# A change to a kernel

A Trainium2 kernel in raw Bass. Each change is traced through the code before it is run; then its result is given, and at the end why.

## The inputs

From the reference program:

~~~python
kernel_name = 'mk_rec_standalone_d1_rec_r8_469b24'
~~~

The reference program's inputs, by name, type and shape:

~~~text
r_dense: float32 [2048, 13]
r_sparse: int32 [2048, 26]
L0_rec_embed_tables: float32 [26, 12500, 32]
L0_rec_att_w_w: float32 [32, 8]
L0_rec_att_w_b: float32 [8]
L0_rec_att_d_w: float32 [8, 1]
L0_rec_att_d_b: float32 [1]
L0_rec_fin_w: float32 [45, 1]
L0_rec_fin_b: float32 [1]
~~~

## The kernel

This version passes the check below. Parts that the changes do not touch are left out, as marked.

~~~python
from contextlib import ExitStack
import concourse.bass as bass
from concourse import mybir
P = 128
G = 4
COL_TILES = 4
PAIRS_C = 4
PAIRS_G = COL_TILES * PAIRS_C
TILE = P // COL_TILES
GROUPS_B = 8
ROWS_G = P // GROUPS_B
PAIRS_B = GROUPS_B * PAIRS_G
RING = 4
HIDDEN = 6
BATCH = 4
ROWS_SP = 32
SP_FIELD = 24
TILES_SP = (1, 2, 2, 1)
PLACED = 2
SP_PLACE = 21
SP_FIRST = 13
LOOK = (3, 9, 15, 19)
CHUNKS = 7
CHUNK_ROWS = 14
PART_ROWS = CHUNKS * CHUNK_ROWS
CHUNK_DT = mybir.dt.float16
PARTS = 2
HALVES = (slice(0, 4), slice(4, 7))
TILE_FIELDS = (1, 2, 4, 5, 6, 8, 9, 10, 11, 13, 14, 16, 18, 20, 22)
TILE_FIELDS_LAST = tuple(range(1, 13))
ONEHOTS = 3
CHUNK_BLOCKS = 4
CHUNK_FIELDS = {0: 1, 1: 6, 2: 11, 3: 17}
ROW_FIELDS = {0: 2, 1: 8, 2: 13, 3: 19}
ROW_DT = mybir.dt.bfloat16
FAR = -2.0 ** 127
SPLIT_FIELD = {2: 4, 3: 8}
DMA_SCRATCH = 8192
DIRECT_LAST = 21
FINALS_HOME_FIELD, LATE_EXP_FIELD, LATE_SUMS_FIELD = 2, 3, 5
FIRST_FIELDS = 13
def layout(n_fields, n_dense):
    at, cols = 0, {}
    for name, width in (("offset", n_fields), ("w", TILE), ("fin", GROUPS_B * TILE), ("d", 2 * TILE), ("bias_a", 1),
                        ("bias_s", 1), ("dense_w", n_dense), ("fin_b", 1), ("ident", P),
                        ("look_chunk", CHUNKS), ("look_row", CHUNK_ROWS), ("row_here", 1)):
        cols[name] = slice(at, at + width)
        at += width
    return cols, at
def attention_fm(nc, dense, sparse, tables, params, look_index, sp_index, chunk_numbers, row_numbers, out):
    f32, i32, f32r = mybir.dt.float32, mybir.dt.int32, mybir.dt.float32r
    ALU, ACT, AX = mybir.AluOpType, mybir.ActivationFunctionType, mybir.AxisListType
    B, F = sparse.shape
    assert P * CHUNKS <= 2 ** 11
    V, D = tables.shape[1:]
    N_DENSE = dense.shape[1]
    T = B // P
    QUADS = T // G
    PAIRS = F * (F - 1) // 2
    GROUPS = -(-PAIRS // PAIRS_G)
    BANKS = -(-GROUPS // GROUPS_B)
    FULL = BANKS - 1
    LAST = PAIRS - (GROUPS - 1) * PAIRS_G
    LAST_C = -(-LAST // COL_TILES)
    EARLY_PAIRS = FULL * PAIRS_B
    END_GROUPS = GROUPS - FULL * GROUPS_B
    WIDTH = (GROUPS - 1) * PAIRS_G + LAST_C * COL_TILES
    COPIES = F - 1
    LOOKS = len(LOOK)
    assert P * PART_ROWS >= V and P * PART_ROWS - V <= V and LOOK[-1] < F - 1 and CHUNK_ROWS * D <= PAIRS_C * P
    TILES_Q = LOOKS * G
    TILES = QUADS * TILES_Q
    assert len(TILE_FIELDS) + 1 == TILES_Q and len(TILE_FIELDS_LAST) == TILES_Q - G and CHUNK_BLOCKS == LOOKS
    def place_of(tile):
        return tile // TILES_Q, tile % TILES_Q // G, tile % G
    def tiles_beside(q, f):
        if f == 0:
            return list(range(G)) if q == 0 else []
        at = G + q * TILES_Q
        fields = TILE_FIELDS + (F,) if q < QUADS - 1 else TILE_FIELDS_LAST
        return [at + k for k, beside in enumerate(fields) if beside == f and at + k < TILES]
    for q in range(QUADS):
        for f in range(1, F):
            for tile in tiles_beside(q, f):
                of, n, g = place_of(tile)
                assert f + 1 < LOOK[n] if of == q else of == q + 1 and LOOK[n] < f
    SHARED_LAST = next(f for f in range(F) if f * (f + 1) // 2 >= (GROUPS_B + 1) * PAIRS_G) - 3
    look_bank, shared_through = [], []
    for q in range(QUADS):
        for f in range(F + 1):
            for tile in tiles_beside(q, f):
                look_bank.append(1 if f <= SHARED_LAST and look_bank and look_bank[-1] == 0 else 0)
        shared_through.append(max(tile for tile in range(len(look_bank)) if look_bank[tile]) + 1)
    def taken_before(tile):
        return max([t + 1 for t in range(tile) if look_bank[t] == look_bank[tile]], default=0)
    def gathers_of(f):
        if f in LOOK:
            return 0
        return G - PLACED if f == SP_FIELD else G
    PLACED_COLS = slice((G - PLACED) * D, G * D)
    assert FIRST_FIELDS <= SP_FIRST < SP_PLACE < SP_FIELD and len(TILES_SP) == QUADS and max(TILES_SP) <= PLACED
    assert SP_FIELD not in LOOK
    assert G * D == P and B % (P * G) == 0 and RING < GROUPS and 1 < END_GROUPS
    pieces = []
    for f in range(F):
        a, end = f * (f - 1) // 2, f * (f + 1) // 2
        while a < end:
            b = min(end, (a // PAIRS_G + 1) * PAIRS_G)
            pieces.append((f, a, b))
            a = b
    PIECES = len(pieces)
    def pieces_before_field(f):
        return sum(1 for piece in pieces if piece[0] < f)
    def pieces_through_group(g):
        return sum(1 for piece in pieces if piece[1] < (g + 1) * PAIRS_G)
    def groups_of(f):
        first, end = f * (f - 1) // 2 // PAIRS_G, f * (f + 1) // 2 // PAIRS_G
        return list(range(first, GROUPS if f == F - 1 else end)) if f else []
    batch_ends = [gr for gr in range(GROUPS) if gr == GROUPS - 1 or
                  gr % BATCH == BATCH - 1 and gr < FULL * GROUPS_B or
                  gr == GROUPS - 4]
    assert groups_of(F - 1) == [GROUPS - 3, GROUPS - 2, GROUPS - 1] and groups_of(F - 2) == [GROUPS - 4]
    BATCHES = len(batch_ends)
    def batches_through_group(gr):
        return 1 + sum(1 for end in batch_ends if end < gr)
    def place(gr):
        return gr % BATCH * 2 + gr % GROUPS_B // BATCH
    EARLY_FIELD = 1 + next(f for f in range(F) if FULL * GROUPS_B in groups_of(f))
    assert EARLY_FIELD < F - 1
    def pairs_c(gr):
        return PAIRS_C if gr < GROUPS - 1 else LAST_C
    def turned_by_dve(q, f):
        return f == F - 1 or q == QUADS - 1 and f >= DIRECT_LAST
    copies = [(q, f) for q in range(QUADS) for f in range(1, F) if not turned_by_dve(q, f)]
    cols, _ = layout(F, N_DENSE)
    ctx = ExitStack()
    with ctx:
        def sb(name, shape, dt=f32):
            return ctx.enter_context(nc.sbuf_tensor(name, shape, dt))
        def psum(name, shape):
            return ctx.enter_context(nc.psum_tensor(name, shape, f32))
        def sem(name):
            return ctx.enter_context(nc.semaphore(name))
        par = sb("par", [P, params.shape[1]])
        ids = sb("ids", [P, T, F], i32)
        clamped = sb("clamped", [P, T, F])
        rows_first = sb("rows_first", [P, G, FIRST_FIELDS], i32)
        rows = sb("rows", [P, T, F], i32)
        emb = sb("emb", [P, F, G * D])
        emb_placed = sb("emb_placed", [P, QUADS, PLACED * D])
        sp_ids = sb("sp_ids", [T, P], i32)
        sp_rows = sb("sp_rows", [T, P], i32)
        look_parts = sb("look_parts", [P, LOOKS, CHUNKS, PARTS, CHUNK_ROWS * D], f32r)
        index = sb("index", [QUADS * LOOKS * G, P], i32)
        index_chunk = sb("index_chunk", [QUADS * LOOKS * G, P], CHUNK_DT)
        spread = sb("spread", [QUADS * LOOKS * G, G], CHUNK_DT)
        chunk_of = sb("chunk_of", [P, CHUNK_BLOCKS, G * P], CHUNK_DT)
        index_row = sb("index_row", [QUADS * LOOKS * G, P], ROW_DT)
        row_hot = sb("row_hot", [CHUNK_ROWS, CHUNK_BLOCKS, G * P], ROW_DT)
        far = sb("far", [CHUNK_ROWS, CHUNK_ROWS, D], ROW_DT)
        onehot = sb("onehot", [P, ONEHOTS, CHUNKS, P], f32r)
        emb_t = sb("emb_t", [P, COPIES, P])
        ring = sb("ring", [P, RING, PAIRS_C, COL_TILES, P])
        hidden = sb("hidden", [P, HIDDEN, PAIRS_C * P])
        shared = sb("shared", [P, 2 * PAIRS_C * P + 2 * G * WIDTH])
# ... lines 166 to 168 left out
        raw_group = {0: 2, 1: 0, 2: 2}
        raw = [ring[:, raw_group[n]:raw_group[n] + 2].rearrange("p r c j b -> p (r c j b)")[:, 0:PART_ROWS * D]
               if n in raw_group else shared[:, 0:PART_ROWS * D] for n in range(LOOKS)]
        raw = [cut.rearrange("p (c x) -> p c x", c=CHUNKS) for cut in raw]
        expd = score[:, :, 0:PAIRS]
        wrap, moved = (score[:].rearrange("p g e -> p (g e)")[:, i * T * F:(i + 1) * T * F].rearrange(
            "p (t f) -> p t f", f=F) for i in range(2))
        index_clamped, index_wrap, index_part = (
            final[0:QUADS * LOOKS * G].rearrange("p g e -> p (g e)")[:, G * P + i * P:G * P + (i + 1) * P] for i in range(3))
        sp_clamped, sp_wrap = (score[0:T].rearrange("p g e -> p (g e)")[:, i * P:(i + 1) * P] for i in range(2))
        neg_max = sb("neg_max", [P, G])
# ... lines 180 to 196 left out
        prob = sb("prob", [P, T])
        turned = [psum(f"turned{i}", [P, PAIRS_C, P]) for i in range(2)]
        first = [psum(f"first{i}", [P, PAIRS_C * P]) for i in range(2)]
        sums_s = psum("sums_s", [P, PAIRS_C * P])
        sums_f = psum("sums_f", [P, PAIRS_C * P])
        back = psum("back", [P, PAIRS_C, P])
        back_end = first[1][:].rearrange("p (c b) -> p c b", b=P)
        assert GROUPS % 2 == 1
        looked_own = psum("looked_own", [P, PAIRS_C * P])
        looked_rows = [bank[:, 0:CHUNK_ROWS * D] for bank in (looked_own[:], back[:].rearrange("p c b -> p (c b)"))]
        chunk_first = first[0][:, 0:G * P]
        raw_copy = [bank[:, 0:CHUNK_ROWS * D] for bank in (sums_s, first[1])]
        chunk_here = [turned[i][:, 2, 0:CHUNKS] for i in range(2)]
        ids_first_in = sem("ids_first_in")
        ids_in = sem("ids_in")
        offsets_in = sem("offsets_in")
        par_in = sem("par_in")
        feats_in = sem("feats_in")
        rows_steps = sem("rows_steps")
        rows_first_ready = sem("rows_first_ready")
        rows_ready = sem("rows_ready")
        sp_ids_in = sem("sp_ids_in")
        sp_steps = sem("sp_steps")
        sp_rows_ready = sem("sp_rows_ready")
        sp_gathered = [sem(f"sp_gathered{i}") for i in range(sum(TILES_SP))]
        placed_gathered = sem("placed_gathered")
        placed = sem("placed")
        gathered = [sem(f"gathered{f}") for f in range(F)]
        transposed = sem("transposed")
        turned_made = sem("turned_made")
        look_table_in = [sem(f"look_table_in{n}") for n in range(len(LOOK))]
        look_table_first_in = sem("look_table_first_in")
        look_raw_copied = sem("look_raw_copied")
        look_high_made = [sem(f"look_high_made{n}") for n in range(len(LOOK))]
        look_low_made = [sem(f"look_low_made{n}") for n in range(len(LOOK))]
        spread_made = sem("spread_made")
        chunk_first_spread = sem("chunk_first_spread")
        index_in = sem("index_in")
        index_steps = sem("index_steps")
        index_chunk_made = sem("index_chunk_made")
        chunk_numbers_home = sem("chunk_numbers_home")
        chunk_of_first_in = sem("chunk_of_first_in")
        chunk_of_in = [sem(f"chunk_of_in{i}") for i in range(CHUNK_BLOCKS)]
        chunk_here_made = sem("chunk_here_made")
        index_row_made = sem("index_row_made")
        row_numbers_home = sem("row_numbers_home")
        rows_of_first_in = sem("rows_of_first_in")
        rows_of_in = [sem(f"rows_of_in{i}") for i in range(CHUNK_BLOCKS)]
# ... lines 245 to 248 left out
        look_taken = sem("look_taken")
        pieces_done = sem("pieces_done")
        first_done = sem("first_done")
        relu_done = sem("relu_done")
        scores_done = sem("scores_done")
        finals_done = sem("finals_done")
        second_s_done = sem("second_s_done")
        second_f_done = sem("second_f_done")
# ... lines 257 to 281 left out
        def scores_in_bank(places):
            return back[:].rearrange("p c (e g j) -> p e g c j", g=G, j=COL_TILES)[:, places]
        def finals_in_bank(places, bank):
            return bank.rearrange("p c (j e g) -> p e g c j", e=GROUPS_B, g=G)[:, places]
        every = slice(0, GROUPS_B)
        end_whole = slice(0, GROUPS_B, 2)
        end_last = slice(place(GROUPS - 1), place(GROUPS - 1) + 1)
        assert END_GROUPS == BATCH + 1
        def pairs_of(tile, gr, n):
            cut = tile[:, :, gr * PAIRS_G:(gr + n) * PAIRS_G]
            return cut.rearrange("p g (e c j) -> p e g c j", c=PAIRS_C, j=COL_TILES)
        def chunk_numbers_of(block, n=1):
            rows = chunk_numbers[block:block + n].rearrange("k x -> (k x)").unsqueeze(0)
            return rows.broadcast_to((P, n * G * P))
        def row_numbers_of(block, n=1):
            rows = row_numbers[block:block + n].rearrange("k x -> (k x)").unsqueeze(0)
            return rows.broadcast_to((CHUNK_ROWS, n * G * P))
        def ends_early_bank(q, gr):
            return q == QUADS - 1 and gr == FULL * GROUPS_B - 1
        block = ctx.enter_context(nc.Block())
        @block.sync
        def _(sp):
            by_tile = sparse.rearrange("(p t) f -> p t f", t=T)
            sp.dma_start(ids[:, 0:G], by_tile[:, 0:G]).then_inc(ids_first_in, 16)
            sp.dma_start(ids[:, G:], by_tile[:, G:]).then_inc(ids_in, 16)
            sp.dma_start(index[:], look_index).then_inc(index_in, 16)
            sp.dma_start(sp_ids[:], sp_index).then_inc(sp_ids_in, 16)
            stacked = tables.rearrange("f v d -> (f v) d")
            def load_table(n):
                rows_n = stacked[LOOK[n] * V:LOOK[n] * V + P * PART_ROWS].rearrange(
                    "(p c i) d -> p c (i d)", p=P, c=CHUNKS)
                if n == 0:
                    sp.dma_start(raw[n][:, HALVES[0]], rows_n[:, HALVES[0]]).then_inc(look_table_first_in, 16)
                    sp.dma_start(raw[n][:, HALVES[1]], rows_n[:, HALVES[1]]).then_inc(look_table_in[n], 16)
                else:
                    sp.dma_start(raw[n], rows_n).then_inc(look_table_in[n], 16)
# ... lines 318 to 321 left out
            for q in range(QUADS):
                for i in range(PLACED - TILES_SP[q], PLACED):
                    t = q * G + G - PLACED + i
                    for p in range(0, P, ROWS_SP):
# ... lines 326 to 335 left out
                        for k in range(ROWS_SP):
                            sp.dma_start(emb_placed[p + k:p + k + 1, q, i * D:(i + 1) * D],
                                         stacked[bass.ds(at[k], 1), :]).then_inc(sp_gathered[tiles], 16)
                    tiles += 1
            sp.wait_ge(prob_done, 1)
# ... lines 341 to 343 left out
        def _(pool):
            stacked = tables.rearrange("f v d -> (f v) d")
            pool.wait_ge(rows_first_ready, 1)
            for q in range(QUADS):
                for f in range(F):
# ... lines 349 to 360 left out
                    for g in range(gathers_of(f)):
                        if q == 0 and f < FIRST_FIELDS:
                            row, at = rows_first[:, g, f:f + 1], f * V * D
                        else:
                            row, at = rows[:, q * G + g, f:f + 1], 0
                        pool.indirect_dma_start(
                            emb[:, f, g * D:(g + 1) * D], None, stacked, bass.IndirectOffsetOnAxis(ap=row, axis=0),
                            element_offset=at,
                        ).then_inc(gathered[f], 16)
        @block.tensor
        def _(pe):
# ... lines 372 to 378 left out
            for g in range(G):
                row = spread[:, g:g + 1].broadcast_to((QUADS * LOOKS * G, P))
                mm = nc.tensor.matmul(chunk_first[:, g * P:(g + 1) * P], row, index_chunk[:], start=True, stop=True)
            mm.then_inc(chunk_first_spread, 1)
            for q in range(QUADS):
                def look_up(tile):
# ... lines 385 to 390 left out
                    for k in range(PARTS):
                        for c in range(CHUNKS):
                            if of == 0 and g == 0 and k == 0 and c in (HALVES[0].start, HALVES[1].start):
                                pe.wait_ge(look_high_made[n], 1 if c == 0 else 2)
                            if of == 0 and g == 0 and k == 1:
                                pe.wait_ge(look_low_made[n], c + 1)
# ... lines 397 to 399 left out
                        pe.wait_ge(row_hot_made, of * LOOKS + n + 1)
                    if tile == 0:
                        pe.wait_ge(far_made, 1)
                    mm = nc.tensor.matmul(looked_rows[look_bank[tile]], row_hot[:, n, g * P:(g + 1) * P],
                                          far[:].rearrange("k i d -> k (i d)"), start=False, stop=True)
                    mm.then_inc(looked, 1)
                def beside(f):
                    for tile in tiles_beside(q, f):
                        look_up(tile)
                def first_products(gr):
                    pe.wait_ge(pieces_done, q * PIECES + pieces_through_group(gr))
                    if gr >= 2:
                        pe.wait_ge(relu_done, q * GROUPS + (gr - 1))
                    if gr == 1 and q:
                        pe.wait_ge(final_done, q * BANKS)
                    n = pairs_c(gr)
                    for j in range(COL_TILES):
                        mm = nc.tensor.matmul(first[gr % 2][j * TILE:(j + 1) * TILE, 0:n * P], w,
                                              ring[:, gr % RING, 0:n, j, :], start=True, stop=True)
                    mm.then_inc(first_done, 1)
                def final_products(gr):
                    n, e = gr // GROUPS_B, gr % GROUPS_B
                    if e == 0 and n:
                        pe.wait_ge(second_f_done, q * FULL + n)
                    row = fin[:, place(gr), :]
                    for j in range(COL_TILES):
                        mm = nc.tensor.matmul(sums_f[j * TILE:(j + 1) * TILE, 0:pairs_c(gr) * P], row,
                                              ring[:, gr % RING, 0:pairs_c(gr), j, :], start=e == 0,
                                              stop=e == GROUPS_B - 1 or gr >= GROUPS - 2, skip_group_check=True)
                    mm.then_inc(finals_done, 1)
                def score_products(batch):
                    first_gr, end = batch_ends[batch - 1] + 1 if batch else 0, batch_ends[batch]
                    n = first_gr // GROUPS_B
                    pe.wait_ge(relu_done, q * GROUPS + (end + 1))
                    if first_gr % GROUPS_B == 0 and n:
                        pe.wait_ge(second_s_done, q * BANKS + n)
                    for gr in range(first_gr, end + 1):
                        tile, half = place(gr) // 2, place(gr) % 2
                        cut = slice(0, pairs_c(gr) * P)
                        mm = nc.tensor.matmul(sums_s[tile * TILE:(tile + 1) * TILE, cut], d_sel[:, half, :],
                                              hidden[:, gr % HIDDEN, cut], start=half == 0,
                                              stop=half == 1 or gr >= FULL * GROUPS_B, skip_group_check=True)
                    mm.then_inc(scores_done, 1)
                def finals_back(n):
                    if n < FULL:
                        pe.wait_ge(second_f_done, q * FULL + (n + 1))
                        if n:
                            pe.wait_ge(score_done, q * FULL + n)
                        else:
                            pe.wait_ge(look_taken, shared_through[q])
                    else:
                        pe.wait_ge(second_f_end_done, q + 1)
                    home = back if n < FULL else back_end
                    for c in range(PAIRS_C):
                        mm = nc.tensor.transpose(home[:, c, :], second_f[:, c * P:(c + 1) * P], ident)
                    mm.then_inc(back_f_done, 1)
                def scores_back(n):
                    pe.wait_ge(second_s_done, q * BANKS + (n + 1))
                    if n < FULL:
                        pe.wait_ge(final_done, q * BANKS + (n + 1))
                    for c in range(PAIRS_C):
                        mm = nc.tensor.transpose(back[:, c, :], second_s[:, c * P:(c + 1) * P], ident)
                    mm.then_inc(back_s_done, 1)
                beside(0)
                for f in range(1, F - 1):
                    done = groups_of(f)
                    for gr in done:
                        if gr == done[-1]:
                            beside(f)
                        first_products(gr)
                        turns = gr and gr % GROUPS_B == 0 and not ends_early_bank(q, gr - 1)
                        if turns:
                            finals_back(gr // GROUPS_B - 1)
                        if gr - 1 in batch_ends and not ends_early_bank(q, gr - 1):
                            score_products(batch_ends.index(gr - 1))
                        final_products(gr)
                        if turns:
                            scores_back(gr // GROUPS_B - 1)
                        if ends_early_bank(q, gr):
                            score_products(batch_ends.index(gr))
                            finals_back(FULL - 1)
                            scores_back(FULL - 1)
                    if not done:
                        beside(f)
                score_products(BATCHES - 2)
                first_products(GROUPS - 3)
                final_products(GROUPS - 3)
                first_products(GROUPS - 2)
                first_products(GROUPS - 1)
                final_products(GROUPS - 2)
                score_products(BATCHES - 1)
                final_products(GROUPS - 1)
# ... lines 492 to 495 left out
        def _(act):
# ... lines 497 to 506 left out
            def make_high(n, part):
                act.wait_ge(look_table_first_in if n == 0 and part == 0 else look_table_in[n], 16)
                nc.scalar.activation(look_parts[:, n, HALVES[part], 0, :], raw[n][:, HALVES[part]], ACT.Copy
                                     ).then_inc(look_high_made[n], 1)
            def copy_raw(n):
                for c in range(CHUNKS):
                    copy = n * CHUNKS + c
                    if copy >= 2:
                        act.wait_ge(look_low_made[(copy - 2) // CHUNKS], (copy - 2) % CHUNKS + 1)
                    nc.scalar.activation(raw_copy[copy % 2], raw[n][:, c], ACT.Copy).then_inc(look_raw_copied, 1)
            make_high(0, 0)
            make_high(0, 1)
# ... lines 519 to 529 left out
            for q in range(QUADS):
                def relu_group(gr):
                    act.wait_ge(first_done, q * GROUPS + (gr + 1))
                    if gr >= HIDDEN:
                        act.wait_ge(scores_done, q * BATCHES + batches_through_group(gr - HIDDEN))
                    cut = slice(0, pairs_c(gr) * P)
                    nc.scalar.activation(hidden[:, gr % HIDDEN, cut], first[gr % 2][:, cut], ACT.Relu,
                                         bias=par[:, cols["bias_a"]]).then_inc(relu_done, 1)
                def copy_finals(n):
                    act.wait_ge(finals_done, q * GROUPS + (n + 1) * GROUPS_B)
                    if n:
                        act.wait_ge(back_f_done, q * BANKS + n)
                    nc.scalar.activation(second_f[:], sums_f[:], ACT.Copy).then_inc(second_f_done, 1)
                def copy_scores(n):
                    act.wait_ge(scores_done, q * BATCHES + batches_through_group(min((n + 1) * GROUPS_B, GROUPS) - 1))
                    if n:
                        act.wait_ge(back_s_done, q * BANKS + n)
                    nc.scalar.activation(second_s[:], sums_s[:], ACT.Identity,
                                         bias=par[:, cols["bias_s"]]).then_inc(second_s_done, 1)
                def exponentiate_late(of):
                    act.wait_ge(max_done, of + 1)
                    for g in range(G):
                        nc.scalar.activation(expd[:, g, EARLY_PAIRS:], score[:, g, EARLY_PAIRS:PAIRS], ACT.Exp,
                                             bias=neg_max[:, g:g + 1],
                                             accum_out=late[:, 0, g:g + 1]).then_inc(late_exp_done, 1)
                        if g == 1:
                            act.wait_ge(rise_done, of + 1)
                            nc.scalar.activation(fade[:], rise[:], ACT.Exp).then_inc(fade_done, 1)
                def finals_home(n, of=q):
                    act.wait_ge(back_f_done, of * BANKS + (n + 1))
                    whole = GROUPS_B if n < FULL else END_GROUPS - 1
                    mv = nc.scalar.activation(pairs_of(final, n * GROUPS_B, whole),
                                              finals_in_bank(every, back[:]) if n < FULL else finals_in_bank(end_whole, back_end), ACT.Copy)
                    if n == FULL:
                        end = final[:, :, (GROUPS - 1) * PAIRS_G:].rearrange("p g (c j) -> p g c j", j=COL_TILES)
                        mv = nc.scalar.activation(end, finals_in_bank(end_last, back_end)[:, 0, :, 0:LAST_C, :], ACT.Copy)
                    mv.then_inc(final_done, 1)
                def scores_home(n):
                    act.wait_ge(back_s_done, q * BANKS + (n + 1))
                    nc.scalar.activation(pairs_of(score, n * GROUPS_B, GROUPS_B), scores_in_bank(every),
                                         ACT.Copy).then_inc(score_done, 1)
                def exponentiate_early():
                    act.wait_ge(early_max_done, q + 1)
                    for g in range(G):
                        nc.scalar.activation(expd[:, g, 0:EARLY_PAIRS], score[:, g, 0:EARLY_PAIRS], ACT.Exp,
                                             bias=neg_max_early[:, g:g + 1],
                                             accum_out=early[:, 0, g:g + 1]).then_inc(early_exp_done, 1)
                def place_rows():
                    act.wait_ge(placed_gathered, (QUADS * PLACED - sum(TILES_SP)) * 16)
                    for i in range(sum(TILES_SP[:q]), sum(TILES_SP[:q + 1])):
                        act.wait_ge(sp_gathered[i], P * 16)
                    nc.scalar.activation(emb[:, SP_FIELD, PLACED_COLS], emb_placed[:, q, :], ACT.Copy
                                         ).then_inc(placed, 1)
                def load_chunks(n):
                    block = (q + 1) * LOOKS + n
                    if block < QUADS * LOOKS:
                        act.wait_ge(onehot_made, (block - LOOKS + 1) * G)
                        act.dma_start(chunk_of[:, n], chunk_numbers_of(block)).then_inc(chunk_of_in[n], 16)
                def load_rows(n):
                    block = (q + 1) * LOOKS + n
                    if block < QUADS * LOOKS:
                        act.wait_ge(looked, (block - LOOKS + 1) * G)
                        act.dma_start(row_hot[:, n], row_numbers_of(block)).then_inc(rows_of_in[n], 16)
                def copy_turned(f):
                    if (q, f) in copies:
                        act.wait_ge(transposed, q * F + (f + 1))
                        if q or f > 1:
                            act.wait_ge(pieces_done, q * PIECES + pieces_before_field(2 if f == 2 else f - 1))
                        nc.scalar.activation(turned[f % 2][:, 0, :], emb_t[:, f, :], ACT.Copy).then_inc(turned_made, 1)
                copy_turned(1)
                for f in range(1, F):
                    if f == SP_PLACE:
                        place_rows()
                    copy_turned(f + 1)
                    if q and f == FINALS_HOME_FIELD:
                        finals_home(FULL, q - 1)
                    if q and f == LATE_EXP_FIELD:
                        exponentiate_late(q - 1)
                    for n in range(LOOKS):
                        if f == CHUNK_FIELDS[n]:
                            load_chunks(n)
                        if f == ROW_FIELDS[n]:
                            load_rows(n)
                    if q == 0:
                        for n in range(2, LOOKS):
                            for part in range(len(HALVES)):
                                if f == SPLIT_FIELD[n] - 1:
                                    make_high(n, part)
                            if f == SPLIT_FIELD[n] - 1:
                                copy_raw(n)
                    done = groups_of(f)
                    for gr in done:
# ... lines 622 to 624 left out
                        if gr % GROUPS_B == GROUPS_B - 1:
                            copy_finals(gr // GROUPS_B)
                        if gr and gr % GROUPS_B == 0 and not ends_early_bank(q, gr - 1):
                            finals_home(gr // GROUPS_B - 1)
                            copy_scores(gr // GROUPS_B - 1)
# ... lines 630 to 634 left out
                copy_scores(FULL)
                if q < QUADS - 1:
                    act.wait_ge(finals_done, (q + 1) * GROUPS)
                    act.wait_ge(back_f_done, q * BANKS + FULL)
                    nc.scalar.activation(second_f[:], sums_f[:], ACT.Copy).then_inc(second_f_end_done, 1)
                else:
                    finals_home(FULL)
                    exponentiate_late(q)
# ... lines 643 to 645 left out
        def _(dve):
# ... lines 647 to 655 left out
            dve.wait_ge(par_in, 16)
            nc.vector.tensor_copy(spread[:], par[0:QUADS * LOOKS * G, cols["ident"]][:, 0:G]).then_inc(spread_made, 1)
            dve.wait_ge(index_in, 16)
            nc.vector.tensor_scalar(index_clamped[:], index[:], float(-V), float(V - 1), ALU.max, ALU.min
                                    ).then_inc(index_steps, 1)
            dve.wait_ge(index_steps, 1)
# ... lines 662 to 684 left out
            def make_onehot(tile, f):
                of, n, g = place_of(tile)
                if g == 0 and tile:
                    make_row_hot(of, n)
                numbers, here = chunk_of[:, n, g * P:(g + 1) * P], chunk_here[f % 2]
                if of == 0 and n == 0:
                    dve.wait_ge(chunk_first_spread, 1)
                    numbers, here = chunk_first[:, g * P:(g + 1) * P], par[:, cols["look_chunk"]]
                elif of == 0:
                    dve.wait_ge(chunk_of_first_in, 16)
                else:
                    dve.wait_ge(chunk_of_in[n], of * 16)
                if tile >= ONEHOTS:
                    dve.wait_ge(looked, tile - ONEHOTS + 1)
                shape = (P, CHUNKS, P)
                nc.vector.tensor_tensor(onehot[:, tile % ONEHOTS], numbers.unsqueeze(1).broadcast_to(shape),
                                        here.unsqueeze(2).broadcast_to(shape), ALU.is_equal).then_inc(onehot_made, 1)
            def make_row_hot(of, n):
                if of == 0:
                    dve.wait_ge(rows_of_first_in, 16)
                else:
                    dve.wait_ge(rows_of_in[n], of * 16)
                nc.vector.tensor_scalar(row_hot[:, n], row_hot[:, n], par[0:CHUNK_ROWS, cols["row_here"]], None,
                                        ALU.is_equal).then_inc(row_hot_made, 1)
            def make_low(n, part):
                dve.wait_ge(look_high_made[n], part + 1)
                for c in range(HALVES[part].start, HALVES[part].stop):
                    copy = n * CHUNKS + c
                    dve.wait_ge(look_raw_copied, copy + 1)
                    nc.vector.tensor_tensor(look_parts[:, n, c, 1, :], raw_copy[copy % 2],
                                            look_parts[:, n, c, 0, :], ALU.subtract).then_inc(look_low_made[n], 1)
# ... lines 716 to 735 left out
            for here in chunk_here:
                nc.vector.tensor_copy(here, par[:, cols["look_chunk"]]).then_inc(chunk_here_made, 1)
            dve.wait_ge(chunk_here_made, 2)
            dve.wait_ge(feats_in, 16)
            dense_w = par[:, cols["dense_w"]].unsqueeze(1).broadcast_to((P, T, N_DENSE))
            nc.vector.tensor_tensor(feats_w[:], feats[:], dense_w, ALU.mult).then_inc(linear_steps, 1)
            dve.wait_ge(linear_steps, 1)
            nc.vector.tensor_reduce(linear[:], feats_w[:], AX.X, ALU.add).then_inc(linear_steps, 1)
            dve.wait_ge(linear_steps, 2)
            nc.vector.tensor_scalar(linear_b[:], linear[:], par[:, cols["fin_b"]], None, ALU.add).then_inc(linear_steps, 1)
            for q in range(QUADS):
                def turn_field(f):
                    if f in LOOK:
                        dve.wait_ge(look_taken, q * TILES_Q + (LOOK.index(f) + 1) * G)
                    if gathers_of(f):
                        dve.wait_ge(gathered[f], (q + 1) * (16 * gathers_of(f)))
                    if f == SP_FIELD:
                        dve.wait_ge(placed, q + 1)
                    if turned_by_dve(q, f):
                        dve.wait_ge(pieces_done, q * PIECES + pieces_before_field(f - 1))
                        tr = nc.vector.transpose(turned[f % 2][:, 0, :], emb[:, f, :])
                    if f < COPIES:
                        tr = nc.vector.transpose(emb_t[:, f, :], emb[:, f, :])
                    tr.then_inc(transposed, 1)
                def take_looked(tile):
                    of, n, g = place_of(tile)
                    dve.wait_ge(looked, tile + 1)
                    nc.vector.tensor_reduce(emb[:, LOOK[n], g * D:(g + 1) * D],
                                            looked_rows[look_bank[tile]].rearrange("p (i d) -> p d i", d=D), AX.X, ALU.max
                                            ).then_inc(look_taken, 1)
                def pair_products(f, a, b):
                    gr, at = a // PAIRS_G, a % PAIRS_G
                    i = a - f * (f - 1) // 2
                    n = b - a
                    if q == 0 and at == 0 and gr in raw_group.values():
                        dve.wait_ge(look_low_made[max(n for n in raw_group if raw_group[n] == gr)], CHUNKS)
                    if at == 0 and gr >= RING:
                        dve.wait_ge(finals_done, q * GROUPS + (gr - RING + 1))
                    slot = ring[:, gr % RING].rearrange("p c j b -> p (c j) b")
                    nc.vector.tensor_tensor(slot[:, at:at + n, :], emb_t[:, i:i + n, :],
                                            turned[f % 2][:, 0, :].unsqueeze(1).broadcast_to((P, n, P)),
                                            ALU.mult).then_inc(pieces_done, 1)
                def late_maximum(of):
                    dve.wait_ge(back_s_done, (of + 1) * BANKS)
                    nc.vector.tensor_copy(pairs_of(score, FULL * GROUPS_B, END_GROUPS - 1),
                                          scores_in_bank(end_whole))
                    end = score[:, :, (GROUPS - 1) * PAIRS_G:].rearrange("p g (c j) -> p g c j", j=COL_TILES)
                    nc.vector.tensor_copy(end, scores_in_bank(end_last)[:, 0, :, 0:LAST_C, :]
                                          ).then_inc(score_end_done, 1)
                    dve.wait_ge(score_end_done, of + 1)
                    nc.vector.tensor_reduce(neg_max_late[:], score[:, :, EARLY_PAIRS:PAIRS], AX.X, ALU.max,
                                            negate=True).then_inc(late_max_done, 1)
                    dve.wait_ge(late_max_done, of + 1)
                    nc.vector.tensor_tensor(neg_max[:], neg_max_early[:], neg_max_late[:], ALU.min).then_inc(max_done, 1)
                    dve.wait_ge(max_done, of + 1)
                    nc.vector.tensor_tensor(rise[:], neg_max[:], neg_max_early[:], ALU.subtract).then_inc(rise_done, 1)
                def late_sums(of):
# ... lines 793 to 808 left out
                    nc.vector.reciprocal(inv[:], total[:, 0]).then_inc(inv_done, 1)
                    dve.wait_ge(late_num_done, (of + 1) * G)
                    nc.vector.tensor_tensor(total[:, 1], faded[:, 1], late[:, 1], ALU.add).then_inc(total_done, 1)
                    dve.wait_ge(total_done, (of + 1) * 2)
                    dve.wait_ge(inv_done, of + 1)
                    nc.vector.tensor_tensor(pooled[:, of * G:(of + 1) * G], total[:, 1], inv[:], ALU.mult).then_inc(pooled_done, 1)
                end_tile = G + (q + 1) * TILES_Q
                if q == 0:
                    for tile in tiles_beside(q, 0)[:-1]:
                        take_looked(tile)
                        if tile == 0:
                            for part in range(len(HALVES)):
                                make_low(1, part)
                        if tile < 2:
                            make_onehot(3 + tile, 0)
                if q:
                    dve.wait_ge(pieces_done, q * PIECES)
                turn_field(0)
                turn_field(1)
                for f in range(F):
                    if q == 0:
                        for n in range(2, LOOKS):
                            for part in range(len(HALVES)):
                                if f == SPLIT_FIELD[n]:
                                    make_low(n, part)
                    if f and turned_by_dve(q, f):
                        turn_field(f)
                        dve.wait_ge(transposed, q * F + (f + 1))
                    elif f:
                        dve.wait_ge(turned_made, copies.index((q, f)) + 1)
                    if 0 < f < F - 1 and not turned_by_dve(q, f + 1):
                        turn_field(f + 1)
                    for tile in tiles_beside(q, f) if f else []:
                        if tile + 1 < TILES:
                            make_onehot(tile + 1, f)
                    for field, a, b in pieces:
                        if field == f:
                            pair_products(f, a, b)
                    before = []
                    if f == 1:
                        before = tiles_beside(q, 0)[-1:] if q == 0 else tiles_beside(q - 1, F)
                    elif f:
                        before = tiles_beside(q, f - 1)
                    if q and f == 1:
                        late_maximum(q - 1)
                    for tile in before:
                        take_looked(tile)
                    if q and f == LATE_SUMS_FIELD:
                        late_sums(q - 1)
                    if f == EARLY_FIELD:
                        dve.wait_ge(score_done, (q + 1) * FULL)
                        nc.vector.tensor_reduce(neg_max_early[:], score[:, :, 0:EARLY_PAIRS], AX.X, ALU.max,
                                                negate=True).then_inc(early_max_done, 1)
                dve.wait_ge(final_done, q * BANKS + FULL)
                for g in range(G):
                    dve.wait_ge(early_exp_done, q * G + (g + 1))
                    nc.vector.tensor_tensor_reduce(
                        out=expd[:, g, 0:EARLY_PAIRS], in0=expd[:, g, 0:EARLY_PAIRS],
                        in1=final[:, g, 0:EARLY_PAIRS], scale=1.0, scalar=0.0, op0=ALU.mult, op1=ALU.add,
                        accum_out=early[:, 1, g:g + 1]).then_inc(early_num_done, 1)
                if q < QUADS - 1:
                    make_onehot(end_tile, 0)
                else:
                    dve.wait_ge(finals_done, (q + 1) * GROUPS)
                    dve.wait_ge(back_f_done, q * BANKS + FULL)
                    nc.vector.tensor_copy(second_f[:], sums_f[:]).then_inc(second_f_end_done, 1)
                    late_maximum(q)
                    late_sums(q)
            dve.wait_ge(pooled_done, QUADS)
            dve.wait_ge(linear_steps, 3)
            nc.vector.tensor_tensor(logit[:], pooled[:], linear_b[:], ALU.add).then_inc(logit_done, 1)
# ... lines 880 to 883 left out
def lay_out_params(att_w, att_b, att_d, att_d_b, fin_w, fin_b, n_fields, vocab):
    import numpy as np
    D, H = att_w.shape
# ... lines 887 to 913 left out
def kernel(r_dense, r_sparse, L0_rec_embed_tables, L0_rec_att_w_w, L0_rec_att_w_b, L0_rec_att_d_w,
# ... lines 915 to 933 left out
    args = [nc.dram_tensor(name, a.shape, mybir.dt.from_np(a.dtype), kind="ExternalInput").ap()
            for name, a in arrays.items()]
    chunk_numbers = nc.dram_tensor("chunk_numbers", (arrays["dense"].shape[0] // (P * G) * len(LOOK), G * P),
                                   CHUNK_DT, kind="Internal").ap()
    row_numbers = nc.dram_tensor("row_numbers", (arrays["dense"].shape[0] // (P * G) * len(LOOK), G * P),
                                 ROW_DT, kind="Internal").ap()
    out = nc.dram_tensor("out", (arrays["dense"].shape[0],), mybir.dt.float32, kind="ExternalOutput").ap()
# ... lines 941 to 943 left out
~~~

## The check

Each version is built for the chip and then run in the instruction-level simulator with its race detector on. The run must end, and the outputs must be finite and agree with the reference within bounds. A version can fail by a data race, a semaphore race, a deadlock, NaN or inf, wrong values, a read of memory that it has not written, or a refusal by the build. The simulator fills memory that was never written with NaN and refuses most reads of bytes that still belong to an earlier tile. The race detector takes semaphore waits and drains, with what follows from them, as order. Queue order serves between TensorE's matmuls and transposes, except in the row-tile case below; on another engine it does not order a compute instruction's write after an earlier compute instruction's read, whatever the distance. It also counts as data races, when nothing orders them, two engines on one PSUM bank and 32-partition quadrant, reads included; two matmuls from different row tiles of one tiling mode into one bank and quadrant; and two Pool instructions in which different Q7 cores both read or both write the same 16 partitions, the cores being counted from each operand's start partition. A wait on an engine's compute instruction covers its earlier compute instructions. Most reads of SBUF or PSUM bytes last written under another tensor's name are refused, padding included.

## Change 1, to the kernel above

~~~diff
--- before.py
+++ after.py
@@ -36,7 +36,6 @@
 FAR = -2.0 ** 127
 SPLIT_FIELD = {2: 4, 3: 8}
 DMA_SCRATCH = 8192
-DIRECT_LAST = 21
 FINALS_HOME_FIELD, LATE_EXP_FIELD, LATE_SUMS_FIELD = 2, 3, 5
 FIRST_FIELDS = 13
 def layout(n_fields, n_dense):
@@ -123,15 +122,14 @@
     BATCHES = len(batch_ends)
     def batches_through_group(gr):
         return 1 + sum(1 for end in batch_ends if end < gr)
+    def slot_of(q, gr):
+        return (q * GROUPS + gr) % RING
     def place(gr):
         return gr % BATCH * 2 + gr % GROUPS_B // BATCH
     EARLY_FIELD = 1 + next(f for f in range(F) if FULL * GROUPS_B in groups_of(f))
     assert EARLY_FIELD < F - 1
     def pairs_c(gr):
         return PAIRS_C if gr < GROUPS - 1 else LAST_C
-    def turned_by_dve(q, f):
-        return f == F - 1 or q == QUADS - 1 and f >= DIRECT_LAST
-    copies = [(q, f) for q in range(QUADS) for f in range(1, F) if not turned_by_dve(q, f)]
     cols, _ = layout(F, N_DENSE)
     ctx = ExitStack()
     with ctx:
@@ -223,7 +221,6 @@
         placed = sem("placed")
         gathered = [sem(f"gathered{f}") for f in range(F)]
         transposed = sem("transposed")
-        turned_made = sem("turned_made")
         look_table_in = [sem(f"look_table_in{n}") for n in range(len(LOOK))]
         look_table_first_in = sem("look_table_first_in")
         look_raw_copied = sem("look_raw_copied")
@@ -415,7 +412,7 @@
                     n = pairs_c(gr)
                     for j in range(COL_TILES):
                         mm = nc.tensor.matmul(first[gr % 2][j * TILE:(j + 1) * TILE, 0:n * P], w,
-                                              ring[:, gr % RING, 0:n, j, :], start=True, stop=True)
+                                              ring[:, slot_of(q, gr), 0:n, j, :], start=True, stop=True)
                     mm.then_inc(first_done, 1)
                 def final_products(gr):
                     n, e = gr // GROUPS_B, gr % GROUPS_B
@@ -424,7 +421,7 @@
                     row = fin[:, place(gr), :]
                     for j in range(COL_TILES):
                         mm = nc.tensor.matmul(sums_f[j * TILE:(j + 1) * TILE, 0:pairs_c(gr) * P], row,
-                                              ring[:, gr % RING, 0:pairs_c(gr), j, :], start=e == 0,
+                                              ring[:, slot_of(q, gr), 0:pairs_c(gr), j, :], start=e == 0,
                                               stop=e == GROUPS_B - 1 or gr >= GROUPS - 2, skip_group_check=True)
                     mm.then_inc(finals_done, 1)
                 def score_products(batch):
@@ -590,17 +587,9 @@
                     if block < QUADS * LOOKS:
                         act.wait_ge(looked, (block - LOOKS + 1) * G)
                         act.dma_start(row_hot[:, n], row_numbers_of(block)).then_inc(rows_of_in[n], 16)
-                def copy_turned(f):
-                    if (q, f) in copies:
-                        act.wait_ge(transposed, q * F + (f + 1))
-                        if q or f > 1:
-                            act.wait_ge(pieces_done, q * PIECES + pieces_before_field(2 if f == 2 else f - 1))
-                        nc.scalar.activation(turned[f % 2][:, 0, :], emb_t[:, f, :], ACT.Copy).then_inc(turned_made, 1)
-                copy_turned(1)
                 for f in range(1, F):
                     if f == SP_PLACE:
                         place_rows()
-                    copy_turned(f + 1)
                     if q and f == FINALS_HOME_FIELD:
                         finals_home(FULL, q - 1)
                     if q and f == LATE_EXP_FIELD:
@@ -751,7 +740,7 @@
                         dve.wait_ge(gathered[f], (q + 1) * (16 * gathers_of(f)))
                     if f == SP_FIELD:
                         dve.wait_ge(placed, q + 1)
-                    if turned_by_dve(q, f):
+                    if f:
                         dve.wait_ge(pieces_done, q * PIECES + pieces_before_field(f - 1))
                         tr = nc.vector.transpose(turned[f % 2][:, 0, :], emb[:, f, :])
                     if f < COPIES:
@@ -769,9 +758,9 @@
                     n = b - a
                     if q == 0 and at == 0 and gr in raw_group.values():
                         dve.wait_ge(look_low_made[max(n for n in raw_group if raw_group[n] == gr)], CHUNKS)
-                    if at == 0 and gr >= RING:
-                        dve.wait_ge(finals_done, q * GROUPS + (gr - RING + 1))
-                    slot = ring[:, gr % RING].rearrange("p c j b -> p (c j) b")
+                    if at == 0 and q * GROUPS + gr >= RING:
+                        dve.wait_ge(finals_done, q * GROUPS + gr - RING + 1)
+                    slot = ring[:, slot_of(q, gr)].rearrange("p c j b -> p (c j) b")
                     nc.vector.tensor_tensor(slot[:, at:at + n, :], emb_t[:, i:i + n, :],
                                             turned[f % 2][:, 0, :].unsqueeze(1).broadcast_to((P, n, P)),
                                             ALU.mult).then_inc(pieces_done, 1)
@@ -824,20 +813,15 @@
                 if q:
                     dve.wait_ge(pieces_done, q * PIECES)
                 turn_field(0)
-                turn_field(1)
                 for f in range(F):
                     if q == 0:
                         for n in range(2, LOOKS):
                             for part in range(len(HALVES)):
                                 if f == SPLIT_FIELD[n]:
                                     make_low(n, part)
-                    if f and turned_by_dve(q, f):
+                    if f:
                         turn_field(f)
                         dve.wait_ge(transposed, q * F + (f + 1))
-                    elif f:
-                        dve.wait_ge(turned_made, copies.index((q, f)) + 1)
-                    if 0 < f < F - 1 and not turned_by_dve(q, f + 1):
-                        turn_field(f + 1)
                     for tile in tiles_beside(q, f) if f else []:
                         if tile + 1 < TILES:
                             make_onehot(tile + 1, f)
~~~

### Trace

1. The hunks in order.
   - `DIRECT_LAST`, `turned_by_dve` and `copies` are removed. `slot_of(q, gr) = (q*GROUPS+gr) % RING` is added.
   - The semaphore `turned_made` is removed.
   - `first_products` and `final_products` read `ring` through `slot_of`.
   - ScalarE loses `copy_turned`, that is, the PSUM write of `turned[f%2][:,0,:]` with its waits on `transposed` and `pieces_done`.
   - `turn_field` transposes straight into `turned` for every f > 0.
   - `pair_products` takes `slot_of` and waits on `finals_done` also in the first groups of later quads.
   - In the field loop `turn_field(f)` runs in iteration f, no longer one ahead.

2. Sizes. The asserts fit F = 26: PAIRS = 325, GROUPS = 21 (odd), FULL = 2, BANKS = 3, LAST = 5, LAST_C = 2, WIDTH = 328. `groups_of(25)` is [18,19,20] and `groups_of(24)` is [17], as asserted. `batch_ends` is 3, 7, 11, 15, 17, 20.

3. Is a ring slot freed before it is rewritten? With N = q*21+gr, the previous user of the slot is N-4, and the wait is `finals_done >= N-3`.
   - q=0, gr=4: slot 0, wait 1. q=1, gr=0: slot 1, wait 18, which is group 17 finished. q=1, gr=3: slot 0, wait 21. q=3, gr=20: N=83, slot 3, wait 80.
   - `final_products(gr)` follows `first_products(gr)` on TensorE in every path, the tail included, so its increment covers both readers.
   - Each group's first piece has `at == 0`, since pieces are cut at multiples of 16. Writer and both readers use the same `slot_of`.

4. Does `raw` still match the ring? In q=0 `slot_of` equals `gr % RING`. Groups 0 and 2 wait for `look_low_made[1]` and `[2]` to reach 7, and those subtractions waited for ScalarE's `look_high_made` and `look_raw_copied`. The overlaid bytes are free.

5. Can the new waits deadlock? In q=1 they need at most finals of q=0. `final_products(20)` needs relu 21 and, through batch 4, `second_s_done` 2. ScalarE gives both without anything from DVE's q=1. No cycle.

6. `transposed` counts: `turn_field(0)` plus f = 1..25 give 26 = F per quad, and the wait is `q*F+(f+1)`. At f < 25 the increment sits on the second transpose, and a wait covers the earlier one into `turned`. At f = 25 the only transpose carries it. At f = 0 `if f:` skips `turned` and `emb_t` carries it.
   `pair_products(f)` reads `emb_t[0..f-1]` and `turned[f%2]`, all under that wait.

7. Write after read of `turned[f%2]`: the last reader is field f-2. The wait `pieces_before_field(f-1)` counts all pieces of fields up to f-2. At f=1 and f=2 in q=1 it equals `PIECES`, which covers fields 25 and 24 of q=0. `emb_t` is covered by `dve.wait_ge(pieces_done, q * PIECES)`, and ScalarE no longer reads it.

8. Legality: a 4-byte write from VectorE to PSUM is allowed, and the Trainium skill says a narrower one is what goes wrong. The same transpose form already served field 25. It yields the value that was copied before. `chunk_here` lies in block 2 of the same banks, disjoint from block 0, and is read by VectorE too, so the printed users of these banks are one engine.

9. Is `emb` ready and not overwritten? `turn_field` waits for `look_taken` at fields 3, 9, 15, 19. Tiles 4..7 are beside 1,2,4,5 and taken by iteration 6; tiles 8..11 by 11; tiles 12..15 by 17. In q=1 tile 19 is taken at f=1, and `turn_field(3)` needs 20. No wait is on a later own instruction.
   Tiles 16..18 overwrite `emb[:,3]` in iterations 19 and later, after the `transposed` waits that include field 3's reads.

10. What did ScalarE's removed waits also order?
   - `place_rows` writes `emb[:,24]` at f=21. Is the read in quad q-1 ordered? Earlier relu groups of q wait on `first_done`, and `first_products` waits on `pieces_done` above `q*PIECES`. VectorE had finished field 24 of q-1. Ordered.
   - `finals_home(FULL, q-1)` at f=2 now has only `back_f_done`. It can overlap VectorE's `tensor_tensor_reduce` at the end of q-1, which reads `final[:, g, 0:256]`. The write covers columns 256..319 and 320..327. Disjoint bytes in SBUF, so no race. Earlier late readers (q-2) are ordered through the relu groups of q-1.
   - `exponentiate_late` waits `max_done` and `rise_done`, and `exponentiate_early` waits `early_max_done`. Both cover older VectorE reads.
   - `hidden[0..2]` rewritten in the next quad: `copy_scores(FULL)` waited for all six batches. `second_s` rewritten by `copy_scores(0)`: `max_done` follows VectorE's wait on `back_s_done`.

11. ScalarE may now run ahead in q=0: `copy_raw(2)` at f=3 and `copy_raw(3)` at f=7 write `sums_s` and `first[1]`. Copy 14 waits `look_low_made[1] >= 6`, and copy 15 waits 7. TensorE first writes `first[1]` for group 1 at f=8, after the pieces of f=8, which come after `make_low(3)`. `sums_s` is first written after group 3. `make_high` waits for its table. No bank meets two engines.

12. What did VectorE get from `turned_made`? It carried ScalarE's wait for `finals_done` of the whole quad into the next one, which protected the ring. Step 3 has an explicit wait in its place.
   Others: `late_maximum` reads `back`. ScalarE's reads there were waited with `score_done >= (q+1)*FULL`, and its `back_s_done` wait covers the TensorE write. Its writes to `neg_max`, `rise` and the late scores follow ScalarE's reads at field 3 of the quad before, ordered through relu, TensorE and `finals_done`. `second_f` in the last quad waits `back_f_done`.
   `late_sums` is partly left out. ScalarE's `finals_home(FULL)` precedes `exponentiate_late` on its queue, so a wait on those exponentials covers it; the wait itself is not printed.

13. Pool's reuse waits are left out. The count and meaning of `transposed` are unchanged, with both reads under one increment. `look_up`'s hidden waits concern semaphores that still exist. The removed names appear on no printed line.

14. Weighing: nothing found that fails. The riskiest access is the ring write in groups 0..3 of a later quad, once ordered through ScalarE. It is closed by `dve.wait_ge(finals_done, q * GROUPS + gr - RING + 1)`. Next is the `turned` write, closed by the `pieces_done` wait. The remaining doubt is a transitive order hidden in omitted lines. The forecast is a pass.

Verdict before the run: it passes the check (chance of passing: 88 in 100).

### Result

The version passed the check. It also gave the right result on a Trainium2 chip.

## Why change 1 passed

A near version failed with a data race:

~~~text
RaceCondition: Single-core race (core 0)
WRITE(ring) without proper synchronization with prior op READ(ring) which is PE instruction #491, but this WRITE is only synchronized with PE instructions through #461.
Prior Instruction I-7207 :  PE Matmult out=[dt.float32@sums_f_set:[[512, 32], [1, 256]]] in=[dt.float32@ring_set:[[8192, 128], [512, 2], [1, 128]], dt.float32@par_set+90:[[544, 128], [1, 32]]] start_tensor_calc=False stop_tensor_calc=True tile_size=(128, 32) tile_position=(0, 0) 
[cut]
~~~

From that version to this one:

~~~diff
--- before.py
+++ after.py
@@ -123,4 +123,6 @@
     def batches_through_group(gr):
         return 1 + sum(1 for end in batch_ends if end < gr)
+    def slot_of(q, gr):
+        return (q * GROUPS + gr) % RING
     def place(gr):
         return gr % BATCH * 2 + gr % GROUPS_B // BATCH
@@ -411,5 +413,5 @@
                     for j in range(COL_TILES):
                         mm = nc.tensor.matmul(first[gr % 2][j * TILE:(j + 1) * TILE, 0:n * P], w,
-                                              ring[:, gr % RING, 0:n, j, :], start=True, stop=True)
+                                              ring[:, slot_of(q, gr), 0:n, j, :], start=True, stop=True)
                     mm.then_inc(first_done, 1)
                 def final_products(gr):
@@ -420,5 +422,5 @@
                     for j in range(COL_TILES):
                         mm = nc.tensor.matmul(sums_f[j * TILE:(j + 1) * TILE, 0:pairs_c(gr) * P], row,
-                                              ring[:, gr % RING, 0:pairs_c(gr), j, :], start=e == 0,
+                                              ring[:, slot_of(q, gr), 0:pairs_c(gr), j, :], start=e == 0,
                                               stop=e == GROUPS_B - 1 or gr >= GROUPS - 2, skip_group_check=True)
                     mm.then_inc(finals_done, 1)
@@ -757,7 +759,7 @@
                     if q == 0 and at == 0 and gr in raw_group.values():
                         dve.wait_ge(look_low_made[max(n for n in raw_group if raw_group[n] == gr)], CHUNKS)
-                    if at == 0 and gr >= RING:
-                        dve.wait_ge(finals_done, q * GROUPS + (gr - RING + 1))
-                    slot = ring[:, gr % RING].rearrange("p c j b -> p (c j) b")
+                    if at == 0 and q * GROUPS + gr >= RING:
+                        dve.wait_ge(finals_done, q * GROUPS + gr - RING + 1)
+                    slot = ring[:, slot_of(q, gr)].rearrange("p c j b -> p (c j) b")
                     nc.vector.tensor_tensor(slot[:, at:at + n, :], emb_t[:, i:i + n, :],
                                             turned[f % 2][:, 0, :].unsqueeze(1).broadcast_to((P, n, P)),
~~~

The easiest place to break is the ring at a quad boundary. Before the change, ScalarE waited `act.wait_ge(finals_done, (q + 1) * GROUPS)`, then ran `copy_turned(1)` of the next quad, and VectorE waited on `turned_made`. That chain held the first ring writes behind the old quad's last finals. Removing `copy_turned` cuts it.

The near version kept `gr % RING` and waited only for `gr >= RING`, so groups 0 to 3 of a later quad had no ring wait. Its message shows a final product with `[512, 2]` in and `[1, 256]` out to `sums_f`. Two column blocks are `LAST_C`, so this is group 20, in slot 20 % 4 = 0. The write is not identified; it is likely group 0 of the next quad, also slot 0.

Now group 0 of quad 1 has number 21 and slot 1, and waits for 21 - 4 + 1 = 18, which covers group 17, that slot's last user. Group 20's slot returns at group 3 of quad 1, with wait 21. Writer and both readers share `slot_of`. The deciding rule, from the check and the message, is that a write needs a wait covering the other engine's earlier read.

The trace in hindsight. The forecast was right. Step 3 decided it, with slots and waits recounted correctly for quads 0, 1 and 3. Step 12 named the lost `turned_made` chain, and step 14 chose the access that the near version broke. Step 12 on `late_sums` and step 13 on Pool's reuse waits and `look_up` rested on left-out lines; the pass settles those doubts for the simulator, and the chip run gave the right result.

To carry over. When a copy step on another engine is removed from a loop, list the waits that its semaphore passed on, and check the first `RING` writes of each later outer trip. Index and wait for the ring by a count that runs on across trips, alike in the writer and every reader.
